# A change to a kernel

A Trainium2 kernel in raw Bass. Each change is traced through the code before it is run; then its result is given, and at the end why.

## The inputs

From the reference program:

~~~python
kernel_name = 'mk_lm_tower_d4_tok_ids256_r4_7a4506'
~~~

The reference program's inputs, by name, type and shape:

~~~text
x: int32 [64, 256]
itok_BS_0_255: int32 [64, 256]
itok_BS_0_511: int32 [64, 256]
itok_BS_0_127: int32 [64, 256]
itok_BS_0_63: int32 [64, 256]
itok_BS_0_3: int32 [64, 256]
L0_tok_E_et: float32 [64, 16]
L0_tok_E_fc: float32 [64, 16]
L0_tok_E_sc: float32 [128, 16]
L0_tok_E_of: float32 [128, 16]
L0_tok_E_tt: float32 [64, 16]
L0_tok_E_rc: float32 [4, 16]
L0_tok_W: float32 [64, 96]
L0_tok_b: float32 [64]
L0_tok_gamma: float32 [64]
L0_tok_beta: float32 [64]
L0_attn_Wq: float32 [64, 64]
L0_attn_Wk: float32 [64, 64]
L0_ffn_gamma: float32 [64]
L0_ffn_beta: float32 [64]
L0_ffn_Wr: float32 [64, 8]
L0_ffn_br: float32 [8]
L0_ffn_W1: float32 [8, 64, 128]
L0_ffn_b1: float32 [8, 128]
L0_ffn_W2: float32 [8, 128, 64]
L0_ffn_b2: float32 [8, 64]
L1_attn_w_qkv: float32 [64, 192]
L1_attn_b_qkv: float32 [192]
L1_attn_w_proj: float32 [64, 64]
L1_attn_b_proj: float32 [64]
L1_ffn_Wr: float32 [64, 8]
L1_ffn_br: float32 [8]
L1_ffn_W1: float32 [8, 64, 128]
L1_ffn_b1: float32 [8, 128]
L1_ffn_W2: float32 [8, 128, 64]
L1_ffn_b2: float32 [8, 64]
L1_ffn_gamma: float32 [64]
L1_ffn_beta: float32 [64]
L2_attn_WQ: float32 [64, 512]
L2_attn_WK: float32 [64, 512]
L2_attn_WV: float32 [64, 512]
L2_attn_Wout: float32 [512, 64]
L2_attn_bout: float32 [64]
L2_ffn_W_gat: float32 [64, 16]
L2_ffn_att_src: float32 [4, 4]
L2_ffn_att_dst: float32 [4, 4]
L2_ffn_b_gat: float32 [16]
L2_ffn_ln_gamma: float32 [16]
L2_ffn_ln_beta: float32 [16]
L2_ffn_W1: float32 [4, 64, 128]
L2_ffn_b1: float32 [4, 128]
L2_ffn_W2: float32 [4, 128, 64]
L2_ffn_b2: float32 [4, 64]
L2_ffn_edge_index: int32 [2, 262144]
L3_attn_w_qkv: float32 [64, 192]
L3_attn_w_proj: float32 [64, 64]
L3_attn_b_proj: float32 [64]
L3_attn_slopes: float32 [8]
L3_ffn_gate_w: float32 [64, 16]
L3_ffn_gate_b: float32 [16]
L3_ffn_w1: float32 [16, 64, 128]
L3_ffn_w2: float32 [16, 64, 128]
L3_ffn_w3: float32 [16, 128, 64]
~~~

## The kernel

This version passes the check below. Parts that the changes do not touch are left out, as marked.

~~~python
from contextlib import ExitStack
import concourse.bass as bass
from concourse import mybir
F32 = mybir.dt.float32
BF16 = mybir.dt.bfloat16
F16 = mybir.dt.float16
F32R = mybir.dt.float32r
I32 = mybir.dt.int32
ACT = mybir.ActivationFunctionType
ALU = mybir.AluOpType
AX = mybir.AxisListType
ds = bass.ds
P = 128
D = 64
B, S = 64, 256
TOKENS = B * S
TILES = TOKENS // P
TPB = S // P
BIG = 1e30
def bc(ap, axis, n):
    shape = list(ap.shape)
    shape.insert(axis, n)
    return ap.unsqueeze(axis).broadcast_to(shape)
# ... lines 24 to 26 left out
def chain(eng, sem, i=0, per=0, base=0):
    n = [0]
    def link(ins):
        n[0] += 1
        ins.then_inc(sem, 1)
        eng.wait_ge(sem, base + i * per + n[0])
    link.count = n
    return link
class Stage:
    def __init__(self, nc, name):
        self.nc, self.name = nc, name
# ... lines 38 to 41 left out
    def sb(self, name, shape, dt=F32):
        return self.ctx.enter_context(self.nc.sbuf_tensor(f"{self.name}_{name}", shape, dt))
    def ps(self, name, shape, dt=F32):
        return self.ctx.enter_context(self.nc.psum_tensor(f"{self.name}_{name}", shape, dt))
    def sem(self, name):
        s = self.nc.alloc_semaphore(f"{self.name}_{name}")
        self.sems.append(s)
        return s
# ... lines 50 to 57 left out
        made = st.sem("made")
# ... lines 59 to 90 left out
        scale = st.sb("scale", [D, 1])
# ... lines 92 to 96 left out
        parts = st.sb("parts", [P, NG, 3, D], BF16)
        lane_in = st.sb("lane_in", [P, 2])
        sel = st.sb("sel", [6, NG, P], BF16)
        spread = st.sb("spread", [P, 2, NG, 512], BF16)
        hot = st.sb("hot", [P, 2, NG, 512], BF16)
        bias = st.sb("bias", [P, D])
# ... lines 103 to 105 left out
        cleared, loaded, own = st.sem("cleared"), st.sem("loaded"), st.sem("vec_own")
        ids_in, ids_cast = st.sem("ids_in"), st.sem("ids_cast")
        sel_ready = st.sem("sel_ready")
        pe_prep, prep_read = st.sem("pe_prep"), st.sem("prep_read")
        abs_sum, weff = st.sem("abs_sum"), st.sem("weff")
        spread_full, spread_moved, hot_full, z_full, z_read, parts_ready = (
            st.sem(n) for n in ("spread_full", "spread_moved", "hot_full", "z_full", "z_read", "parts_ready"))
# ... lines 113 to 116 left out
            def _(sp):
                sp.dma_start(w[:], W).then_inc(loaded, 16)
                sp.dma_start(bias[:], b.partition_broadcast(P)).then_inc(loaded, 16)
                sp.wait_ge(cleared, 1)
                for n, grp in enumerate(groups):
                    for m, k in enumerate(grp):
                        sp.dma_start(eg[64 * m:64 * m + V[k], n, EMB * k:EMB * (k + 1)], tables[k]).then_inc(loaded, 16)
# ... lines 124 to 253 left out
        mean, var, std, rstd, gap = (st.sb(n, [P, TILES]) for n in ("mean", "var", "std", "rstd", "gap"))
# ... lines 255 to 258 left out
        params, own = st.sem("params"), st.sem("vec_own")
        var_ready, std_ready = st.sem("var_ready"), st.sem("std_ready")
        normed, turned, evacuated, kept = (st.sem(n) for n in ("normed", "turned", "evacuated", "kept"))
# ... lines 262 to 266 left out
                def _(sp):
                    for c in range(2 * NI):
                        sp.wait_ge(evacuated, 4 + 2 * (c + 1))
                        s = slice(c * HT * P, (c + 1) * HT * P)
                        sp.dma_start(g.XT[D:P, s], g.XT[0:D, s]).then_inc(doubled_in, 16)
                    sp.wait_ge(doubled_in, 16 * 2 * NI)
# ... lines 273 to 371 left out
    ones = doubled or constant
# ... lines 373 to 376 left out
        mean, var, std, rstd, shift, gap = (st.sb(n, [P, TILES]) for n in ("mean", "var", "std", "rstd", "shift", "gap"))
# ... lines 378 to 380 left out
        params, own, ones_made, pool_own = (st.sem(n) for n in ("params", "vec_own", "ones_made", "pool_own"))
        var_ready, std_ready, scaled = st.sem("var_ready"), st.sem("std_ready"), st.sem("scaled")
# ... lines 383 to 562 left out
    rev = st.sb("rev", [n, E])
    v1, v2, r, w1, w2 = (st.sb(x, [n, N]) for x in ("v1", "v2", "r", "w1", "w2"))
    made = st.sem("rev_made")
# ... lines 566 to 593 left out
def route(nc, g, name, Wr, br, E, ahead, probs=False):
    with Stage(nc, name) as st:
        lg, gt = st.sb("L", [P, TILES, E]), st.sb("G", [P, TILES, E])
        L, G = lg[:], gt[:]
        w = st.sb("w", [P, E])
        bias = st.sb("bias", [P, E])
# ... lines 600 to 603 left out
        loaded, own, part_full = st.sem("loaded"), st.sem("vec_own"), st.sem("part_full")
        if probs:
            rsum, mx = st.sb("rsum", [P, TILES]), st.sb("mx", [P, TILES])
            shifted, exped = st.sem("shifted"), st.sem("exped")
        hot, tmp = g.X[:, :, 0:E], g.X[:, :, E:2 * E]
        gates = GateSplit(nc, g, st, E, tmp)
# ... lines 610 to 612 left out
            def _(sp):
                sp.dma_start(w[0:D, :], Wr).then_inc(loaded, 16)
                sp.dma_start(w[D:P, :], Wr).then_inc(loaded, 16)
                sp.dma_start(bias[:], br.partition_broadcast(P)).then_inc(loaded, 16)
                ahead.sync(sp)
# ... lines 618 to 650 left out
            def _(pool):
                parts["pool"](pool)
                gates.gpsimd()
                ahead.gpsimd(pool)
            @block.scalar
            def _(act):
                if probs:
                    act.wait_ge(shifted, 1)
                    nc.scalar.activation(L, L, ACT.Exp).then_inc(exped, 1)
                else:
                    parts["act"](act)
                gates.scalar(act)
class GateSplit:
    def __init__(self, nc, g, st, E, scratch):
        self.nc, self.g, self.E = nc, g, E
        self.g3 = g.GT[:, TOKENS // 2:].rearrange("p (t c) -> p t c", c=D)
        self.rest = scratch
        self.pt = [st.ps(f"gt{k}", [P, 8 * P], BF16) for k in range(2)]
        self.split, self.turned, self.moved, self.zeroed = (
            st.sem(n) for n in ("gates_split", "gates_turned", "gates_moved", "gates_zeroed"))
    def gpsimd(self):
        self.nc.gpsimd.memset(self.g.GT[:, TOKENS // 2:].bitcast(F32), 0.0).then_inc(self.zeroed, 1)
    def vector(self, eng, link, G):
        v, E = self.nc.vector, self.E
# ... lines 675 to 690 left out
    def scalar(self, act):
        for c in range(TILES // 16):
            act.wait_ge(self.turned, c + 1)
            self.nc.scalar.copy(self.g.GT[:, c * 8 * P:(c + 1) * 8 * P], self.pt[c % 2][:]).then_inc(self.moved, 1)
def ratio_steps(nc, v, link, st, L, G, E, hot, tmp):
    N = L.shape[1]
    rev = st.sb("rev", [P, E])
    best, r, total = (st.sb(x, [P, N]) for x in ("best", "r", "total"))
    made = st.sem("rev_made")
    v.wait_ge(made, 1)
    for turn in range(2):
# ... lines 702 to 720 left out
class ExpertTables:
    def __init__(self, nc, st, W1, W2, b1=None, b2=None, Wg=None):
        E, _, F = W1.shape
        self.nc, self.E, self.F, self.gated = nc, E, F, Wg is not None
# ... lines 725 to 727 left out
        self.w2 = st.sb("w2", [F, E, D])
        self.b1s, self.b2f = (None, None) if self.gated else (st.sb("b1", [F, E]), st.sb("b2f", [P, D]))
        self.pick = st.sb("pick", [P, E, P], BF16)
        self.loaded, self.cleared, self.picked = st.sem("loaded"), st.sem("cleared"), st.sem("picked")
        self.LOADS = 5 if self.gated else 10
    def sync(self, sp):
        W1, W2, b1, b2, Wg = self.sources
        E, halves, loaded = self.E, (slice(0, D), slice(D, P)), self.loaded
        for half in halves:
# ... lines 737 to 754 left out
        done = 0
        for base in (0, D):
# ... lines 757 to 761 left out
def experts(nc, g, name, tables, target=None, hide=0, measure=False):
    E, F, gated = tables.E, tables.F, tables.gated
    U = 512
    NB = TOKENS // (2 * U)
    NU = NB * E
    SLOTS = 1 if gated else 2
    w1, wg, w2, b1s, b2f, pick, LOADS = (tables.w1, tables.wg, tables.w2, tables.b1s, tables.b2f, tables.pick, tables.LOADS)
    loaded, picked = tables.loaded, tables.picked
    halves = [slice(0, D), slice(D, P)]
    with Stage(nc, name) as st:
# ... lines 772 to 775 left out
        hid = st.sb("hid", [F, 2, 2, U])
        yT = st.sb("yT", [P, U])
        hp = [st.ps(f"hp{s}", [F, 2, U]) for s in range(SLOTS)]
        h2 = st.ps("h2", [F, 2, U]) if gated else None
        gp = st.ps("gp", [F, 2, U])
        yp = st.ps("yp", [P, U])
        yt = st.ps("yt", [P, U])
        own = st.sem("vec_own")
        hp_full, h2_full, gp_full, act_done, product_ready, hid_full, hid_used = (
            st.sem(n) for n in ("hp_full", "h2_full", "gp_full", "act_done", "product_ready", "hid_full", "hid_used"))
        y_moved, y_turned, y_added, b2_ready = (st.sem(n) for n in ("y_moved", "y_turned", "y_added", "b2_ready"))
        with nc.Block() as block:
            @block.sync
            def _(sp):
                for _ in range(hide):
                    g.order.sync(sp)
            @block.tensor
            def _(pe):
# ... lines 794 to 797 left out
                def hidden(u, w, bank):
                    i, e = divmod(u, E)
                    for odd, half in enumerate(halves):
                        m = nc.tensor.matmul(bank[:, odd, :], w[half, e, :], g.XT[half, i * U:(i + 1) * U], start=True, stop=True)
                    return m
# ... lines 803 to 831 left out
                def turn_back(i):
# ... lines 833 to 856 left out
            def _(act):
                act.wait_ge(loaded, 16 * LOADS)
                def move_y(i):
                    act.wait_ge(hid_used, (i + 1) * E)
                    if i:
                        act.wait_ge(y_turned, i)
                    nc.scalar.copy(yT[:], yp[:]).then_inc(y_moved, 1)
                for u in range(NU):
                    i, e = divmod(u, E)
                    act.wait_ge(hp_full, u + 1)
                    if u >= 2:
                        act.wait_ge(hid_full, u - 1)
                    if gated:
                        nc.scalar.activation(act_out[:, u % 2], hp[u % SLOTS][:], ACT.Silu).then_inc(act_done, 1)
                    else:
                        nc.scalar.activation(act_out[:, u % 2], hp[u % SLOTS][:], ACT.Gelu, bias=b1s[:, e:e + 1]).then_inc(act_done, 1)
# ... lines 873 to 876 left out
            def _(v):
                link = chain(v, own)
                v.wait_ge(loaded, 16 * LOADS)
                if not gated:
                    nc.vector.tensor_copy(b2s[0][:], b2f[:]).then_inc(b2_ready, 1)
                    v.wait_ge(b2_ready, 1)
                    link(nc.vector.tensor_tensor(rest[:], b2f[:], b2s[0][:], ALU.subtract))
                    nc.vector.tensor_copy(b2s[1][:], rest[:]).then_inc(b2_ready, 1)
                    v.wait_ge(b2_ready, 2)
                    link(nc.vector.tensor_tensor(rest[:], rest[:], b2s[1][:], ALU.subtract))
                    nc.vector.tensor_copy(b2s[2][:], rest[:]).then_inc(b2_ready, 1)
                def add(i):
                    v.wait_ge(y_turned, i + 1)
                    h = target[:, 8 * i:8 * i + 8, :].rearrange("p t d -> p (t d)")
                    nc.vector.tensor_tensor(h, h, yt[:], ALU.add).then_inc(y_added, 1)
                def moments(i):
                    v.wait_ge(y_added, i + 1)
# ... lines 894 to 896 left out
                for u in range(NU):
# ... lines 898 to 906 left out
                    nc.vector.tensor_tensor(hid[:, u % 2], act_out[:, u % 2], gp[:], ALU.mult).then_inc(hid_full, 1)
# ... lines 908 to 917 left out
def allocate(nc, ctx):
    g = Shared()
    def sb(name, shape, dt=F32):
        return ctx.enter_context(nc.sbuf_tensor(name, shape, dt))
    g.H = sb("H", [P, TILES, D])
    g.X = sb("X", [P, TILES, D])
    g.part_room = nc.alloc_sbuf_tensor_at("part_room", [P, TOKENS // 4], F32R, offset=nc.sbuf_base - TOKENS * D * 4 // P)
    g.XT = sb("XT", [P, TOKENS])
    g.GT = sb("GT", [P, TOKENS], BF16)
    g.hot_room = nc.alloc_sbuf_tensor_at("hot_room", [P, 4 * 1024], F32R, offset=nc.sbuf_base - 2 * TOKENS + 12 * 1024)
    g.ident, g.ones = sb("ident", [P, P]), sb("ones", [P, P])
    g.identb = sb("identb", [P, P], BF16)
    g.stats = sb("stats", [P, TILES, 6])
    g.eps, g.lane = sb("eps", [P, 1]), sb("lane", [P, 1])
    return g
def store(nc, g, out):
    with Stage(nc, "store") as st:
        stored = st.sem("stored")
        o = out.rearrange("b (j p) d -> p (b j) d", p=P)
        with nc.Block() as block:
            @block.sync
            def _(sp):
                for q in range(4):
# ... lines 941 to 947 stand in the diff
    with Stage(nc, "attx") as kept:
        xs = kept.sb("xs", [P, TILES, W])
        layernorm(nc, g, "ln_a0", g.H, keep=xs[:, :, 0:D], transposed=True, packed=True,
                  room=g.X[:, 0:TILES // 4, :].rearrange("p (k t) d -> p k t d", k=2))
        with Stage(nc, "atta") as st:
            wq, wk = st.sb("wq", [D, 2, D]), st.sb("wk", [D, D])
            M = st.sb("M", [P, 2, D])
            tT = st.sb("tT", [P, 2, S])
            prob, probT = (g.X[:].rearrange("p t d -> p (t d)")[:, n * 2 * TPB * S:(n + 1) * 2 * TPB * S].rearrange(
                "p (k a s) -> p k a s", k=2, a=TPB) for n in range(2))
            mx, nm = st.sb("mx", [P, 2, TPB]), st.sb("nm", [P, 2, TPB])
            rr = st.sb("rr", [P, 2, TPB])
            s_p = [st.ps(f"s_p{k}", [P, TPB, 512]) for k in range(2)]
            t_p = st.ps("t_p", [P, TPB, 512])
            pt, op = st.ps("pt", [P, TPB, S]), st.ps("op", [P, 512])
# ... lines 963 to 966 left out
            sums = op[:, 0:TPB * W].rearrange("p (a c) -> p a c", c=W)
            def score_region(b):
                return s_p[b % 2][:, :, 0:S].rearrange("p a (q k) -> p a q k", q=TPB)
            with nc.Block() as block:
                @block.sync
                def _(sp):
# ... lines 973 to 978 stand in the diff
                def _(pool):
                    nc.gpsimd.memset(xs[:, :, D:W], 1.0).then_inc(ones_set, 1)
                @block.tensor
                def _(pe):
                    pe.wait_ge(loaded, 48)
                    nc.tensor.matmul(op[:, 0:D], wq[:].rearrange("e n d -> e (n d)"), wk[:], start=True, stop=True).then_inc(M_made, 1)
                    pe.wait_ge(M_ready, 2)
                    pe.wait_ge(ones_set, 1)
                    def half_x(b, a):
                        return g.XT[halves[a], b * P:(b + 1) * P]
# ... lines 989 to 1004 left out
                    def turn(b):
# ... lines 1006 to 1085 left out
def attn2(nc, g, q, I):
    turned_norm(nc, g, "ln_ac", g.H, doubled=True)
    HEADS = 8
    HP = HEADS // 2
    NB = 4
    scale = float((D / HEADS) ** -0.5)
    halves = [slice(0, D), slice(D, P)]
    with Stage(nc, "attc") as st:
# ... lines 1094 to 1106 left out
        mx, nm, rs, lnv, r = (st.sb(n, [P, 2, 2, HP, TPB]) for n in ("mx", "nm", "rs", "lnv", "r"))
# ... lines 1108 to 1112 left out
        op, small = st.ps("op", [P, 512]), st.ps("small", [P, 512])
# ... lines 1114 to 1343 left out
                def add(b):
                    v.wait_ge(o_turned, b + 1)
                    h = g.H[:, b * TPB:(b + 1) * TPB, :].rearrange("p a d -> p (a d)")
                    vec.tensor_tensor(h, h, ott, ALU.add).then_inc(h_added, 1)
# ... lines 1348 to 1375 left out
def attn1(nc, g, I):
    turned_norm(nc, g, "ln_attb", g.H, constant=True)
    HEADS, DH, NEIGHBOURS = 8, 8, 31
    SETS, GROUPS, ROWS = 2, 4, 32
    NB = 4
    AHEAD = 2
    ONES = 2 * DH
    scale = float(DH ** -0.5)
    halves = [slice(0, D), slice(D, P)]
    lanes = [slice(ROWS * c, ROWS * c + ROWS) for c in range(GROUPS)]
    with Stage(nc, "attb") as st:
        w, first_row, bias = st.sb("w", [P, 3 * D]), st.sb("first_row", [P, 3 * D]), st.sb("bias", [P, 3 * D])
# ... lines 1388 to 1396 left out
        mx = st.sb("mx", [P, 2, 2, SETS, GROUPS])
        rows = st.sb("rows", [2 * HEADS, 2, P])
        total, o = st.sb("total", [P, 2, P]), st.sb("o", [P, 2, 2, P])
        oT = st.sb("oT", [P, 2, S])
        r1, r2 = st.ps("r1", [P, GROUPS, 512]), st.ps("r2", [P, GROUPS, 512])
        scores_p = r1[:].rearrange("p c (u s k) -> p c u s k", u=2, s=SETS)
        turned_p = r2[:].rearrange("p c (u s k) -> p c u s k", u=2, s=SETS)
# ... lines 1404 to 1601 left out
                def add(b):
                    if b % 8 == 0:
                        v.wait_ge(biased, b // 8 + 1)
                    h = g.H[:, b * TPB:(b + 1) * TPB, :].rearrange("p a d -> p (a d)")
                    return vec.tensor_tensor(h, h, add_p, ALU.add)
# ... lines 1607 to 1623 left out
def attn3(nc, g, I):
    turned_norm(nc, g, "ln_attd", g.H, known=True)
    HEADS, DH = 8, 8
    SETS, GROUPS, ROWS = 2, 4, 32
    NB = 4
    halves = [slice(0, D), slice(D, P)]
    lanes = [slice(ROWS * c, ROWS * c + ROWS) for c in range(GROUPS)]
    with Stage(nc, "attd") as st:
        w = st.sb("w", [P, 3 * D])
        both = st.sb("both", [P, 3 * D])
# ... lines 1634 to 1648 left out
        r1, r2 = st.ps("r1", [P, GROUPS, 512]), st.ps("r2", [P, GROUPS, 512])
# ... lines 1650 to 1659 left out
        LOADS = 16 * 4 + 16 * HEADS
        with nc.Block() as block:
# ... lines 1662 to 1673 left out
            def _(pool):
# ... lines 1675 to 1680 left out
                nc.gpsimd.affine_select(out=decay[:], in_=decay[:], compare_op=ALU.is_ge, fill=0.0, base=0,
                                        pattern=[[0, GROUPS], [0, SETS], [1, P]], channel_multiplier=-1).then_inc(decay_ready, 1)
# ... lines 1683 to 1755 left out
            def _(act):
# ... lines 1757 to 1770 left out
                m.then_inc(exped, 1)
                nc.scalar.activation(kdec[:], tmp8[:], ACT.Exp).then_inc(exped, 1)
                for s in range(SETS):
                    m = nc.scalar.activation(qdec[:, s, :], pos[:], ACT.Exp, scale=nslope_p[:, s:s + 1])
                m.then_inc(exped, 1)
# ... lines 1776 to 1781 left out
            def _(v):
# ... lines 1783 to 1794 left out
                vec.tensor_copy(both[halves[1], 2 * D:3 * D], w[halves[1], 2 * D:3 * D]).then_inc(ready, 1)
                vec.tensor_scalar(nslope[:], nslope[:], -1.0, None, ALU.mult).then_inc(tabs, 1)
                v.wait_ge(made, 3)
# ... lines 1798 to 1803 left out
                vec.reduce_sum(nslope_p[:], mine[:], AX.X).then_inc(tabs, 1)
                v.wait_ge(exped, 3)
# ... lines 1806 to 1820 left out
                def add(b):
                    if b % 8 == 0:
                        v.wait_ge(biased, b // 8 + 1)
                    h = g.H[:, b * TPB:(b + 1) * TPB, :].rearrange("p a d -> p (a d)")
                    return vec.tensor_tensor(h, h, add_p, ALU.add)
# ... lines 1826 to 1830 left out
                def decay_queries(b):
                    v.wait_ge(qk_moved, b + 1)
                    vec.tensor_tensor(qd[:, b % NB], q[:, b % NB, :, P:S], qdec[:], ALU.mult).then_inc(qd_ready, 1)
                for i in range(-1, B + 2):
# ... lines 1835 to 1839 left out
                    if 0 <= i < B:
                        m = move_state(i)
                    if 0 <= i - 2 < B:
                        m = add(i - 2)
                    m.then_inc(misc_read, 1)
                    if i + 1 < B:
                        decay_queries(i + 1)
# ... lines 1847 to 1933 stand in the diff
ROW = EDGES // P
KEY_BASE = 0x20000000
NODE_BITS = 14
LOW = TOKENS - 1
SAMPLES = 32
HIDDEN = {'atta': 64, 'expa': 128, 'attb': 64, 'expb': 125}
class EdgeOrder:
    def __init__(self, nc, g, q, st):
        self.nc, self.g, self.q = nc, g, q
        rooms = [g.XT[:, TOKENS // 2 + n * ROW:TOKENS // 2 + (n + 1) * ROW] for n in range(3)]
        self.bufs, self.other = rooms[0:2], rooms[2]
        self.plus, self.minus, self.turn = st.sb("plus", [P, 8]), st.sb("minus", [P, 8]), st.sb("turn", [P, 6])
        self.lane_i, self.bits = st.sb("lane_i", [P, 1], I32), st.sb("bits", [P, 1], I32)
        self.node, self.lane, self.block, self.start = (st.sb(n, [P, TILES]) for n in ("node", "lane", "block", "start"))
        self.index = st.sb("index", [P, TILES], I32)
        self.stepped, self.loaded, self.signs_own = st.sem("stepped"), st.sem("edges_in"), st.sem("signs_own")
        self.swapped = [st.sem(f"swapped{h}") for h in range(2)]
        self.gathered = [st.sem(f"gathered{k}") for k in range(2)]
# ... lines 1952 to 1975 left out
        self.at = {"vector": 0, "sync": 0}
# ... lines 1977 to 1986 left out
    def load(self, sp, edges):
        rows = edges.rearrange("two (p f) -> two p f", p=P)
        sp.dma_start(self.bufs[0].bitcast(I32), rows[0]).then_inc(self.loaded, 16)
        sp.dma_start(self.other.bitcast(I32), rows[1]).then_inc(self.loaded, 16)
    def signs(self, v):
        vec = self.nc.vector
        link = chain(v, self.signs_own)
# ... lines 1994 to 2002 left out
        vec, n = self.nc.vector, self.at["vector"]
# ... lines 2004 to 2062 left out
    def search(self, pool):
        gp, g = self.nc.gpsimd, self.g
        C = 16
        chunks = TILES // C
        done = [0]
# ... lines 2068 to 2074 left out
        def look(table, width, turn, counts):
            rooms = [x[:, 0:C * width].rearrange("p (c w) -> p c w", w=width) for x in places]
            def fetch(n):
                for c in range(n * C, (n + 1) * C):
                    gp.indirect_dma_start(out=rooms[n % 2][:, c - n * C, :], out_offset=None, in_=table,
                                          in_offset=bass.IndirectOffsetOnAxis(ap=self.index[:, c:c + 1], axis=0)
# ... lines 2081 to 2109 left out
TAB = CH + HEADS2
ST = 2 * HEADS2 + CH
class Gat:
    def __init__(self, nc, g, ctx):
        def sb(name, shape, dt=F32):
            return ctx.enter_context(nc.sbuf_tensor("gat_" + name, shape, dt))
# ... lines 2116 to 2132 left out
        self.table = ctx.enter_context(nc.sbuf_tensor("gat_table", [P, TILES, TAB], F32))
# ... lines 2134 to 2142 left out
        parts = st.sb("parts", [P, 2])
        count, hot, tri = st.sb("count", [P, P]), st.sb("hot", [P, 2, P]), st.sb("tri", [P, P])
        iota = st.sb("iota", [P, P])
        tot, ones = st.sb("tot", [P, TILES]), st.sb("ones", [P, TILES])
        count_p, sums_p = st.ps("count_p", [P, P]), st.ps("sums_p", [P, 2, TILES])
        made, own, floats, sampled, hot_ready, counted, copied, summed = (
            st.sem(n) for n in ("made", "vec_own", "floats", "sampled", "hot_ready", "counted", "copied", "summed"))
# ... lines 2150 to 2152 left out
            def _(pool):
                nc.gpsimd.iota(iota[:], pattern=[[1, P]], base=0, channel_multiplier=0,
                               allow_small_or_imprecise_dtypes=True).then_inc(made, 1)
                nc.gpsimd.memset(tri[:], 1.0).then_inc(made, 1)
                pool.wait_ge(made, 2)
                nc.gpsimd.affine_select(out=tri[:], in_=tri[:], compare_op=ALU.is_gt, fill=0.0, base=0,
                                        pattern=[[1, P]], channel_multiplier=-1).then_inc(made, 1)
            @block.sync
            def _(sp):
                sp.dma_start(q.t_keys, keys).then_inc(order.stored, 16)
                sp.wait_ge(floats, 1)
                sp.dma_start(q.t_blocks.rearrange("(p n) w -> p (n w)", p=P), spare).then_inc(order.stored, 16)
                sp.wait_ge(sampled, 1)
                sp.dma_start(q.t_samples, samples[:]).then_inc(order.stored, 16)
            @block.tensor
            def _(pe):
                pe.wait_ge(hot_ready, 2)
                nc.tensor.matmul(count_p[:], hot[:, 0, :], hot[:, 1, :], start=True, stop=True).then_inc(counted, 1)
                pe.wait_ge(copied, 1)
                pe.wait_ge(made, 3)
                nc.tensor.matmul(sums_p[:, 0, :], g.ones[:], count[:], start=True, stop=True)
                nc.tensor.matmul(sums_p[:, 1, :], tri[:], count[:], start=True, stop=True).then_inc(summed, 1)
# ... lines 2175 to 2206 left out
        own, shift_ready, shifted, ends_ready, ends_out = (
            st.sem(n) for n in ("vec_own", "shift_ready", "shifted", "ends_ready", "ends_out"))
# ... lines 2209 to 2211 left out
            def _(sp):
                sp.wait_ge(ends_ready, 1)
                with nc.allow_non_contiguous_dma(reason="two columns, turned"):
                    sp.dma_start(q.t_edge_dst.rearrange("two p -> p two"), ends[:]).then_inc(ends_out, 16)
                sp.wait_ge(ends_out, 16)
            @block.tensor
            def _(pe):
                pe.wait_ge(shift_ready, 1)
                nc.tensor.matmul(next_p[:], shift[:], start[:], start=True, stop=False)
                nc.tensor.matmul(next_p[:], wrap[:], later[:], start=False, stop=True).then_inc(shifted, 1)
# ... lines 2222 to 2254 left out
GROUPS, PER_GROUP = 7, 4
# ... lines 2256 to 2258 left out
BLOCKS = 4
# ... lines 2260 to 2271 left out
        self.table = q.t_place
# ... lines 2273 to 2275 left out
    def vector(self, v):
        vec = self.nc.vector
        whole = self.whole.bitcast(I32)
        vec.tensor_scalar(whole.rearrange("p (n c) -> p n c", c=ON_PE), self.src, LOW_BITS, None,
                          ALU.logical_shift_right).then_inc(self.split, 1)
        v.wait_ge(self.split, 1)
        vec.tensor_copy(self.place, whole).then_inc(self.placed, 1)
    def tensor(self, pe):
        pe.wait_ge(self.placed, 1)
        for n, (at, width) in enumerate(self.blocks):
            m = self.nc.tensor.transpose(self.pt[0:width, n * P:(n + 1) * P], self.place[:, at:at + width], self.g.ident[:])
        m.then_inc(self.places_turned, 1)
    def scalar(self, act):
        act.wait_ge(self.places_turned, 1)
        full, (_, width) = len(self.blocks) - 1, self.blocks[-1]
        for a, b, rows in ((0, 512, P), (512, full * P, P), (full * P, (full + 1) * P, width)):
            if b > a:
                m = self.nc.scalar.copy(self.turned[0:rows, a:b], self.pt[0:rows, a:b])
        m.then_inc(self.places_moved, 1)
    def sync(self, sp):
        full, (at, width) = len(self.blocks) - 1, self.blocks[-1]
        sp.wait_ge(self.places_moved, 1)
        sp.dma_start(self.table[0:at, :].rearrange("(b c) e -> c b e", c=P),
                     self.turned[:, 0:full * P].rearrange("p (b e) -> p b e", e=P)).then_inc(self.places_out, 16)
        sp.dma_start(self.table[at:at + width, :], self.turned[0:width, full * P:]).then_inc(self.places_out, 16)
# ... lines 2301 to 2340 left out
            def _(pe):
                pe.wait_ge(loaded, 64)
                for t in range(TILES):
                    half, c = slice(D * (t % 2), D * (t % 2) + D), t // 2
                    m = nc.tensor.matmul(hp[:, t % 2, c, :], g.XT[half, c * P:(c + 1) * P], w[half, :], start=True, stop=True)
                m.then_inc(full, 1)
                places.tensor(pe)
            @block.scalar
            def _(act):
                places.scalar(act)
# ... lines 2351 to 2389 left out
    def __init__(self, st, parts, C, decay=None, reset=None):
        self.C = C
        self.diff = st.sb("diff", [parts, 2, C, HEADS2])
        self.reset = st.sb("reset", [parts, C]) if reset is None else reset
        self.decay = st.sb("decay", [parts, C, HEADS2]) if decay is None else decay
        self.addend = st.sb("addend", [parts, C, HEADS2 + CH])
# ... lines 2396 to 2760 left out
            def _(act):
                act.wait_ge(diff_ready, 1)
                nc.scalar.activation(soft.diff[:], soft.diff[:], ACT.Exp).then_inc(exped, 1)
                act.wait_ge(diff_ready, 2)
                nc.scalar.activation(weight[:], weight[:], ACT.Exp).then_inc(weighed, 1)
# ... lines 2766 to 2801 left out
def node_gates(nc, g, q, b_gat, gamma, beta, ahead):
    E = 4
    GROUPS = 4
    GT = TILES // GROUPS
    with Stage(nc, "gates") as st:
# ... lines 2807 to 2813 left out
        mean = st.sb("mean", [P, TILES])
        L, G = (st.sb(n, [P, TILES, E]) for n in ("L", "G"))
        hot, tmp = (g.XT[:, at:at + TILES * E].rearrange("p (t e) -> p t e", e=E) for at in (TOKENS // 2, TOKENS // 2 + TILES * E))
        own, loaded, diff_ready, exped, var_ready, std_ready = (
            st.sem(n) for n in ("vec_own", "loaded", "diff_ready", "exped", "var_ready", "std_ready"))
        gathered = [st.sem(f"gathered{n}") for n in range(GROUPS)]
        gates = GateSplit(nc, g, st, E, tmp[:])
        with nc.Block() as block:
            parts = {}
            @block.sync
            def _(sp):
                for n, t in enumerate((b_gat, gamma, beta)):
                    sp.dma_start(params[:, n, :], t.partition_broadcast(P)).then_inc(loaded, 16)
                ahead.sync(sp)
            @block.vector
            def _(v):
# ... lines 2830 to 2834 left out
                for n in range(GROUPS):
                    s = slice(n * GT, (n + 1) * GT)
                    v.wait_ge(gathered[n], 16 * GT)
                    link(vec.tensor_tensor(m[:, s], run[:, s, 0:HEADS2], own_e[:, s], ALU.max))
                    vec.tensor_tensor(diff[:, n, 0], run[:, s, 0:HEADS2], m[:, s], ALU.subtract)
                    vec.tensor_tensor(diff[:, n, 1], own_e[:, s], m[:, s], ALU.subtract).then_inc(diff_ready, 1)
                    v.wait_ge(exped, n + 1)
# ... lines 2842 to 2857 left out
                    done = vec.reduce_sum(mean[:, s], part[:, s], AX.X)
                    link(done) if n + 1 < GROUPS else done.then_inc(var_ready, 1)
# ... lines 2860 to 2870 left out
            def _(act):
                for n in range(GROUPS):
                    act.wait_ge(diff_ready, n + 1)
                    nc.scalar.activation(diff[:, n], diff[:, n], ACT.Exp).then_inc(exped, 1)
                act.wait_ge(var_ready, 1)
                nc.scalar.activation(mean[:], mean[:], ACT.Sqrt, bias=g.eps[:], scale=1.0 / CH).then_inc(std_ready, 1)
# ... lines 2877 to 2879 left out
            def _(pool):
                for t in range(TILES):
                    nc.gpsimd.indirect_dma_start(
                        out=run[:, t, :], out_offset=None, in_=q.t_state,
                        in_offset=bass.IndirectOffsetOnAxis(ap=q.end_row[:, t:t + 1], axis=0)).then_inc(gathered[t // GT], 16)
# ... lines 2885 to 2888 left out
            def _(pe):
                gates.tensor(pe)
def ffn2(nc, g, q, I):
    turned_norm(nc, g, "ln_f2", g.H, known=True)
    with Stage(nc, "expc_in") as kept:
        tables = ExpertTables(nc, kept, I["L2_ffn_W1"], I["L2_ffn_W2"], I["L2_ffn_b1"], I["L2_ffn_b2"])
        with ExitStack() as ctx:
            q.tables(nc, ctx)
# ... lines 2897 to 2899 left out
            node_gates(nc, g, q, I["L2_ffn_b_gat"], I["L2_ffn_ln_gamma"], I["L2_ffn_ln_beta"], ahead=tables)
        experts(nc, g, "expc", tables, target=g.H, measure=True)
def forward(nc, g, I, out):
    ids = [I[k] for k in ("x", "itok_BS_0_255", "itok_BS_0_511", "itok_BS_0_127", "itok_BS_0_63", "itok_BS_0_3")]
    tables = [I["L0_tok_E_" + k] for k in ("et", "fc", "sc", "of", "tt", "rc")]
    with ExitStack() as ctx:
        q = Gat(nc, g, ctx)
        with Stage(nc, "order") as st:
            g.order = EdgeOrder(nc, g, q, st)
# ... lines 2909 to 2922 stand in the diff
    attn3(nc, g, I)
    turned_norm(nc, g, "ln_f3", g.H, known=True)
    with Stage(nc, "expd_in") as kept:
        tables_d = ExpertTables(nc, kept, I["L3_ffn_w1"], I["L3_ffn_w3"], Wg=I["L3_ffn_w2"])
        route(nc, g, "routd", I["L3_ffn_gate_w"], I["L3_ffn_gate_b"], 16, probs=True, ahead=tables_d)
        experts(nc, g, "expd", tables_d, target=g.H)
# ... lines 2929 to 2957 left out
~~~

## The check

Each version is built for the chip and then run in the instruction-level simulator with its race detector on. The run must end, and the outputs must be finite and agree with the reference within bounds. A version can fail by a data race, a semaphore race, a deadlock, NaN or inf, wrong values, a read of memory that it has not written, or a refusal by the build. The simulator fills memory that was never written with NaN and refuses most reads of bytes that still belong to an earlier tile.

## Change 1, to the kernel above

~~~diff
--- before.py
+++ after.py
@@ -941,7 +941,7 @@
                     t = slice(q * TILES // 4, (q + 1) * TILES // 4)
                     sp.dma_start(o[:, t, :], g.H[:, t, :]).then_inc(stored, 16)
                 sp.wait_ge(stored, 64)
-def attn0(nc, g, I):
+def attn0(nc, g, I, pairs):
     scale = D ** -0.5
     halves = [slice(0, D), slice(D, P)]
     W = D + 1
@@ -973,6 +973,7 @@
                     for n in range(2):
                         sp.dma_start(wq[:, n, :], I["L0_attn_Wq"]).then_inc(loaded, 16)
                     sp.dma_start(wk[:], I["L0_attn_Wk"]).then_inc(loaded, 16)
+                    pairs.sync(sp)
                     for _ in range(HIDDEN["atta"]):
                         g.order.sync(sp)
                 @block.gpsimd
@@ -1847,87 +1848,226 @@
                     if 0 <= i - 3:
                         moments(i - 3)
                 link(moments(B - 1))
-def route_sequences(nc, g, name, Wr, br, E, ahead):
+PAIR = 2 * (2 * D + D)
+class PairTable:
+    def __init__(self, nc, st, W1, W2):
+        self.E = E = W1.shape[0]
+        self.W1, self.W2 = W1, W2
+        self.table = nc.dram_tensor("expert_pairs", [E * E * P, PAIR], F32).ap()
+        self.built = st.sem("pairs_built")
+        self.BUILDS = 6 * E
+    def sync(self, sp):
+        E = self.E
+        rows = self.table.rearrange("(a c p) (s f) -> a c p s f", a=E, c=E, s=2)
+        for e in range(E):
+            for half in range(2):
+                d = slice(half * D, half * D + D)
+                source = bc(self.W1[e], 1, E)
+                sp.dma_start(rows[e, :, d, 0, 0:P].rearrange("c d f -> d c f"), source).then_inc(self.built, 16)
+                sp.dma_start(rows[:, e, d, 1, 0:P].rearrange("a d f -> d a f"), source).then_inc(self.built, 16)
+            source = bc(self.W2[e], 1, E)
+            sp.dma_start(rows[e, :, :, 0, P:P + D].rearrange("c p f -> p c f"), source).then_inc(self.built, 16)
+            sp.dma_start(rows[:, e, :, 1, P:P + D].rearrange("a p f -> p a f"), source).then_inc(self.built, 16)
+def sequence_experts(nc, g, name, pairs, Wr, br, b1, b2, target, hide):
+    E = pairs.E
+    NB, NH = 6, 3
+    SLOT_RATE = -(-hide // B)
     capacity = float(-(-TOKENS * 5 // (4 * E)))
+    halves = [slice(0, D), slice(D, P)]
     with Stage(nc, name) as st:
         w, bias = st.sb("w", [P, E]), st.sb("bias", [B, E])
+        b1s, b2s = st.sb("b1", [E, P]), st.sb("b2", [E, 2, D])
+        rev = st.sb("rev", [B, E])
         mean = st.sb("mean", [P, B])
-        rw, load, hot, tmp, gt = (st.sb(n, [B, 1, E]) for n in ("rw", "load", "hot", "tmp", "gt"))
-        mx, rs = st.sb("mx", [B, 1]), st.sb("rs", [B, 1])
-        diag = st.sb("diag", [B, B, E])
-        G = st.sb("G", [P, TILES, E])
-        rest = st.sb("rest", [P, TILES, E])
-        small = st.ps("small", [P, 2, E])
-        spread = st.ps("spread", [P, B, E])
-        loaded, own = st.sem("loaded"), st.sem("vec_own")
-        mean_ready, product, probs_ready, diag_ready = (st.sem(n) for n in ("mean_ready", "product", "probs_ready", "diag_ready"))
-        shifted, exped = st.sem("shifted"), st.sem("exped")
-        gates = GateSplit(nc, g, st, E, rest[:])
+        rw, load, tmp = (st.sb(n, [B, 1, E]) for n in ("rw", "load", "tmp"))
+        hots = st.sb("hots", [B, 3, E])
+        mx, rs, best1, best2, r1, r2, w2e = (st.sb(n, [B, 1]) for n in ("mx", "rs", "best1", "best2", "r1", "r2", "w2e"))
+        vals, diag = st.sb("vals", [B, 3]), st.sb("diag", [B, 3, B])
+        idx = st.sb("idx", [P, B], I32)
+        hotT, sel = st.sb("hotT", [E, 3, B]), st.sb("sel", [P, 3, B])
+        chosen = st.sb("chosen", [P, NB, PAIR])
+        hid = st.sb("hid", [P, NH, 2, S])
+        yT = st.sb("yT", [P, 2, P])
+        spread, misc = st.ps("spread", [P, 3, B]), st.ps("misc", [P, 512])
+        small = misc[:, 0:2 * E].rearrange("p (n e) -> p n e", n=2)
+        turned_p = misc[0:E, 128:128 + 3 * B].rearrange("e (n b) -> e n b", n=3)
+        sel_p = misc[:, 320:320 + 3 * B]
+        hp = [st.ps(f"hp{n}", [P, 2, 512]) for n in range(2)]
+        yp, yt = [st.ps("yp", [P, 512]), misc], st.ps("yt", [P, 512])
+        names = ("loaded", "made", "own", "mean_ready", "product", "probs_ready", "shifted", "exped", "gap_ready", "gap_exped",
+                 "vals_ready", "spread_full", "hots_turned", "idx_ready", "hotT_ready", "sel_full", "sel_ready",
+                 "scaled", "hp_full", "hid_full", "used", "y_moved", "y_turned", "y_added")
+        (loaded, made, own, mean_ready, product, probs_ready, shifted, exped, gap_ready, gap_exped,
+         vals_ready, spread_full, hots_turned, idx_ready, hotT_ready, sel_full, sel_ready,
+         scaled, hp_full, hid_full, used, y_moved, y_turned, y_added) = (st.sem(n) for n in names)
+        gathered = [st.sem(f"gathered{n}") for n in range(NB)]
         with nc.Block() as block:
-            parts = {}
             @block.sync
             def _(sp):
-                sp.dma_start(w[0:D, :], Wr).then_inc(loaded, 16)
-                sp.dma_start(w[D:P, :], Wr).then_inc(loaded, 16)
+                for half in halves:
+                    sp.dma_start(w[half, :], Wr).then_inc(loaded, 16)
                 sp.dma_start(bias[:], br.partition_broadcast(B)).then_inc(loaded, 16)
-                ahead.sync(sp)
+                sp.dma_start(b1s[:], b1).then_inc(loaded, 16)
+                for n in range(2):
+                    sp.dma_start(b2s[:, n, :], b2).then_inc(loaded, 16)
+                for _ in range(hide):
+                    g.order.sync(sp)
+            @block.gpsimd
+            def _(pool):
+                nc.gpsimd.iota(rev[:], pattern=[[-1, E]], base=E, channel_multiplier=0,
+                               allow_small_or_imprecise_dtypes=True).then_inc(made, 1)
+                pool.wait_ge(pairs.built, 16 * pairs.BUILDS)
+                pool.wait_ge(idx_ready, 1)
+                for b in range(B):
+                    if b >= NB:
+                        pool.wait_ge(used, b - NB + 1)
+                    nc.gpsimd.indirect_dma_start(
+                        out=chosen[:, b % NB, :], out_offset=None, in_=pairs.table,
+                        in_offset=bass.IndirectOffsetOnAxis(ap=idx[:, b:b + 1], axis=0)).then_inc(gathered[b % NB], 16)
             @block.tensor
             def _(pe):
-                pe.wait_ge(loaded, 48)
+                pe.wait_ge(loaded, 96)
                 pe.wait_ge(mean_ready, 1)
                 nc.tensor.matmul(small[0:B, 0, :], mean[:], w[:], start=True, stop=True).then_inc(product, 1)
                 pe.wait_ge(probs_ready, 1)
                 nc.tensor.matmul(small[0:B, 1, :], g.ones[0:B, 0:B], rw[:, 0, :], start=True, stop=True).then_inc(product, 1)
-                pe.wait_ge(diag_ready, 1)
-                nc.tensor.matmul(spread[:], g.ones[0:B, :], diag[:], start=True, stop=True).then_inc(product, 1)
-                gates.tensor(pe)
-            @block.vector
-            def _(v):
-                link = chain(v, own)
-                def softmax(turn):
-                    link(nc.vector.tensor_reduce(mx[:], rw[:], AX.XY, ALU.max))
-                    nc.vector.tensor_scalar(rw[:], rw[:], mx[:], None, ALU.subtract).then_inc(shifted, 1)
-                    v.wait_ge(exped, turn)
-                    link(nc.vector.tensor_reduce(rs[:], rw[:], AX.XY, ALU.add))
-                    link(nc.vector.reciprocal(rs[:], rs[:]))
-                link(nc.vector.reduce_sum(mean[:], g.XT[:, 0:TOKENS // 2].rearrange("d (b q) -> d b q", q=P), AX.X))
-                nc.vector.tensor_scalar(mean[:], mean[:], 1.0 / S, None, ALU.mult).then_inc(mean_ready, 1)
-                v.wait_ge(loaded, 48)
-                v.wait_ge(product, 1)
-                link(nc.vector.tensor_tensor(rw[:, 0, :], small[0:B, 0, :], bias[:], ALU.add))
-                softmax(1)
-                nc.vector.tensor_scalar(rw[:], rw[:], rs[:], None, ALU.mult).then_inc(probs_ready, 1)
-                v.wait_ge(product, 2)
-                link(nc.vector.tensor_scalar(load[:, 0, :], small[0:B, 1, :], float(S), None, ALU.mult))
-                link(nc.vector.reciprocal(load[:], load[:]))
-                link(nc.vector.tensor_scalar(load[:], load[:], capacity, 1.0, ALU.mult, ALU.min))
-                link(nc.vector.tensor_tensor(rw[:], rw[:], load[:], ALU.mult))
-                softmax(2)
-                link(nc.vector.tensor_scalar(rw[:], rw[:], rs[:], None, ALU.mult))
-                vec, parts["pool"], parts["act"] = top2_steps(nc, v, link, st, rw[:], gt[:], E, hot[:], tmp[:])
-                vec()
-                nc.vector.tensor_tensor(diag[:], bc(g.ident[0:B, 0:B], 2, E), bc(gt[:, 0, :], 1, B), ALU.mult).then_inc(diag_ready, 1)
-                v.wait_ge(product, 3)
-                link(nc.vector.tensor_copy(G[:].rearrange("p (b a) e -> p b a e", a=TPB), bc(spread[:], 2, TPB)))
-                gates.vector(v, link, G[:])
-            @block.gpsimd
-            def _(pool):
-                parts["pool"](pool)
-                gates.gpsimd()
-                ahead.gpsimd(pool)
+                pe.wait_ge(vals_ready, 1)
+                nc.tensor.matmul(spread[:], g.ones[0:B, :], diag[:], start=True, stop=True).then_inc(spread_full, 1)
+                for n in range(3):
+                    m = nc.tensor.transpose(turned_p[:, n, :], hots[:, n, :], g.ident[0:B, 0:B])
+                m.then_inc(hots_turned, 1)
+                pe.wait_ge(hotT_ready, 1)
+                nc.tensor.matmul(sel_p[:, 0:2 * B], b1s[:], hotT[:, 0:2, :], start=True, stop=True)
+                nc.tensor.matmul(sel_p[:, 2 * B:], b2s[:].rearrange("e n d -> e (n d)"), hotT[:, 2, :],
+                                 start=True, stop=True).then_inc(sel_full, 1)
+                def hidden(b):
+                    pe.wait_ge(gathered[b % NB], 16 * (b // NB + 1))
+                    if b >= 2:
+                        pe.wait_ge(hid_full, b - 1)
+                    for e in range(2):
+                        for a, half in enumerate(halves):
+                            m = nc.tensor.matmul(hp[b % 2][:, a, e * P:(e + 1) * P], chosen[half, b % NB, e * 3 * D:e * 3 * D + P],
+                                                 g.XT[half, b * P:(b + 1) * P], start=True, stop=True)
+                    m.then_inc(hp_full, 1)
+                def out(b):
+                    pe.wait_ge(hid_full, b + 1)
+                    pe.wait_ge(scaled, b + 1)
+                    if b == 0:
+                        pe.wait_ge(sel_ready, 1)
+                    if b >= 2:
+                        pe.wait_ge(y_moved, b - 1)
+                    for e in range(2):
+                        for a, half in enumerate(halves):
+                            m = nc.tensor.matmul(yp[b % 2][half, 0:P], chosen[:, b % NB, e * 3 * D + P:(e + 1) * 3 * D],
+                                                 hid[:, b % NH, e, a * P:(a + 1) * P], start=e == 0, stop=e == 1)
+                    m.then_inc(used, 1)
+                def turn_back(b):
+                    pe.wait_ge(y_moved, b + 1)
+                    if b:
+                        pe.wait_ge(y_added, b)
+                    nc.tensor.transpose(yt[:, 0:P], yT[:, b % 2, :], g.ident[:]).then_inc(y_turned, 1)
+                for i in range(B + 3):
+                    if i < B:
+                        hidden(i)
+                    if 0 <= i - 2 < B:
+                        out(i - 2)
+                    if 0 <= i - 3:
+                        turn_back(i - 3)
             @block.scalar
             def _(act):
                 for turn in range(2):
                     act.wait_ge(shifted, turn + 1)
                     nc.scalar.activation(rw[:], rw[:], ACT.Exp).then_inc(exped, 1)
-                parts["act"](act)
-                gates.scalar(act)
-def ffn1(nc, g, q, I):
+                act.wait_ge(gap_ready, 1)
+                nc.scalar.activation(w2e[:], best2[:], ACT.Exp).then_inc(gap_exped, 1)
+                act.wait_ge(sel_ready, 1)
+                def hide_units(b):
+                    act.wait_ge(hp_full, b + 1)
+                    if b >= NH:
+                        act.wait_ge(used, b - NH + 1)
+                    for e in range(2):
+                        m = nc.scalar.activation(hid[:, b % NH, e, :].rearrange("p (a t) -> p a t", a=TPB), hp[b % 2][:, :, e * P:(e + 1) * P], ACT.Gelu, bias=sel[:, e, b:b + 1])
+                    m.then_inc(hid_full, 1)
+                def move_y(b):
+                    act.wait_ge(used, b + 1)
+                    if b >= 2:
+                        act.wait_ge(y_turned, b - 1)
+                    nc.scalar.activation(yT[:, b % 2, :], yp[b % 2][:, 0:P], ACT.Identity, bias=sel[:, 2, b:b + 1]).then_inc(y_moved, 1)
+                for i in range(B + 2):
+                    if i < B:
+                        hide_units(i)
+                    if 0 <= i - 2:
+                        move_y(i - 2)
+            @block.vector
+            def _(v):
+                vec = nc.vector
+                link = chain(v, own)
+                def softmax(turn):
+                    link(vec.tensor_reduce(mx[:], rw[:], AX.XY, ALU.max))
+                    vec.tensor_scalar(rw[:], rw[:], mx[:], None, ALU.subtract).then_inc(shifted, 1)
+                    v.wait_ge(exped, turn)
+                    link(vec.tensor_reduce(rs[:], rw[:], AX.XY, ALU.add))
+                    link(vec.reciprocal(rs[:], rs[:]))
+                link(vec.reduce_sum(mean[:], g.XT[:, 0:TOKENS // 2].rearrange("d (b q) -> d b q", q=P), AX.X))
+                vec.tensor_scalar(mean[:], mean[:], 1.0 / S, None, ALU.mult).then_inc(mean_ready, 1)
+                v.wait_ge(loaded, 96)
+                v.wait_ge(product, 1)
+                link(vec.tensor_tensor(rw[:, 0, :], small[0:B, 0, :], bias[:], ALU.add))
+                softmax(1)
+                vec.tensor_scalar(rw[:], rw[:], rs[:], None, ALU.mult).then_inc(probs_ready, 1)
+                v.wait_ge(product, 2)
+                link(vec.tensor_scalar(load[:, 0, :], small[0:B, 1, :], float(S), None, ALU.mult))
+                link(vec.reciprocal(load[:], load[:]))
+                link(vec.tensor_scalar(load[:], load[:], capacity, 1.0, ALU.mult, ALU.min))
+                link(vec.tensor_tensor(rw[:], rw[:], load[:], ALU.mult))
+                softmax(2)
+                link(vec.tensor_scalar(rw[:], rw[:], rs[:], None, ALU.mult))
+                v.wait_ge(made, 1)
+                for n, (best, r) in enumerate(((best1, r1), (best2, r2))):
+                    link(vec.tensor_reduce(best[:], rw[:], AX.XY, ALU.max))
+                    link(vec.tensor_scalar(tmp[:], rw[:], best[:], None, ALU.is_equal))
+                    link(vec.tensor_tensor(tmp[:, 0, :], tmp[:, 0, :], rev[:], ALU.mult))
+                    link(vec.tensor_reduce(r[:], tmp[:], AX.XY, ALU.max))
+                    link(vec.tensor_scalar(hots[:, n, :], rev[:], r[:], None, ALU.is_equal))
+                    if n == 0:
+                        link(vec.scalar_tensor_tensor(rw[:, 0, :], hots[:, 0, :], -3e38, rw[:, 0, :], ALU.mult, ALU.add))
+                vec.tensor_tensor(best2[:], best2[:], best1[:], ALU.subtract).then_inc(gap_ready, 1)
+                link(vec.tensor_scalar(vals[:, 0:1], r1[:], -float(E), float(E * E + E), ALU.mult, ALU.add))
+                link(vec.tensor_tensor(vals[:, 0:1], vals[:, 0:1], r2[:], ALU.subtract))
+                v.wait_ge(gap_exped, 1)
+                link(vec.tensor_scalar(vals[:, 1:2], w2e[:], 1.0, None, ALU.add))
+                link(vec.reciprocal(vals[:, 1:2], vals[:, 1:2]))
+                link(vec.tensor_tensor(vals[:, 2:3], w2e[:], vals[:, 1:2], ALU.mult))
+                link(vec.tensor_scalar(hots[:, 2, :], hots[:, 0, :], vals[:, 1:2], None, ALU.mult))
+                link(vec.scalar_tensor_tensor(hots[:, 2, :], hots[:, 1, :], vals[:, 2:3], hots[:, 2, :], ALU.mult, ALU.add))
+                vec.tensor_tensor(diag[:], bc(g.ident[0:B, 0:B], 1, 3), bc(vals[:], 2, B), ALU.mult).then_inc(vals_ready, 1)
+                v.wait_ge(spread_full, 1)
+                vec.tensor_scalar(idx[:], spread[:, 0, :], float(P), g.lane[:], ALU.mult, ALU.add).then_inc(idx_ready, 1)
+                v.wait_ge(hots_turned, 1)
+                vec.tensor_copy(hotT[:], turned_p).then_inc(hotT_ready, 1)
+                v.wait_ge(sel_full, 1)
+                vec.tensor_copy(sel[:].rearrange("p n b -> p (n b)"), sel_p).then_inc(sel_ready, 1)
+                def scale(b):
+                    v.wait_ge(gathered[b % NB], 16 * (b // NB + 1))
+                    w2 = chosen[:, b % NB, :].rearrange("p (s f) -> p s f", s=2)[:, :, P:]
+                    vec.tensor_tensor(w2, w2, bc(spread[:, 1:3, b], 2, D), ALU.mult).then_inc(scaled, 1)
+                def add(b):
+                    v.wait_ge(y_turned, b + 1)
+                    x = target[:, TPB * b:TPB * b + TPB, :].rearrange("p a d -> p (a d)")
+                    vec.tensor_tensor(x, x, yt[:, 0:P], ALU.add).then_inc(y_added, 1)
+                done = 0
+                for i in range(B + 3):
+                    if i < B:
+                        scale(i)
+                    while done < hide and done < (i + 1) * SLOT_RATE:
+                        g.order.vector(v)
+                        done += 1
+                    if 0 <= i - 3:
+                        add(i - 3)
+                v.wait_ge(y_added, B)
+def ffn1(nc, g, q, pairs, I):
     turned_norm(nc, g, "ln_f1", g.H, keep=g.X)
-    with Stage(nc, "expb_in") as kept:
-        tables = ExpertTables(nc, kept, I["L1_ffn_W1"], I["L1_ffn_W2"], I["L1_ffn_b1"], I["L1_ffn_b2"])
-        route_sequences(nc, g, "routb", I["L1_ffn_Wr"], I["L1_ffn_br"], 8, ahead=tables)
-        experts(nc, g, "expb", tables, target=g.X, hide=HIDDEN["expb"])
+    sequence_experts(nc, g, "expb", pairs, I["L1_ffn_Wr"], I["L1_ffn_br"], I["L1_ffn_b1"], I["L1_ffn_b2"], g.X, HIDDEN["expb"])
     lane_of_nodes(nc, g, q, g.order)
     layernorm(nc, g, "ln_out1", g.X, I["L1_ffn_gamma"], I["L1_ffn_beta"], add=g.H, drained=(g.order.stored, 48))
 EDGES = 262144
@@ -2909,14 +3049,15 @@
             constants(nc, g)
             embed(nc, g, ids, tables, I["L0_tok_W"], I["L0_tok_b"])
             layernorm(nc, g, "ln_tok", g.H, I["L0_tok_gamma"], I["L0_tok_beta"], keep=g.H, edges=I["L2_ffn_edge_index"])
-            attn0(nc, g, I)
+            pairs = PairTable(nc, st, I["L1_ffn_W1"], I["L1_ffn_W2"])
+            attn0(nc, g, I, pairs)
             turned_norm(nc, g, "ln_in0", g.H, again=(I["L0_ffn_gamma"], I["L0_ffn_beta"]))
             with Stage(nc, "expa_in") as kept:
                 tables_a = ExpertTables(nc, kept, I["L0_ffn_W1"], I["L0_ffn_W2"], I["L0_ffn_b1"], I["L0_ffn_b2"])
                 route(nc, g, "routa", I["L0_ffn_Wr"], I["L0_ffn_br"], 8, ahead=tables_a)
                 experts(nc, g, "expa", tables_a, target=g.H, hide=HIDDEN["expa"])
             attn1(nc, g, I)
-            ffn1(nc, g, q, I)
+            ffn1(nc, g, q, pairs, I)
             attn2(nc, g, q, I)
             locate_runs(nc, g, q, g.order)
         ffn2(nc, g, q, I)
~~~

### Trace

1. Hunks in order.
 - `attn0` gains `pairs`.
 - Its SP queue gains `pairs.sync(sp)`.
 - `PairTable` adds the DRAM table `expert_pairs` [8192, 384] and the semaphore `pairs_built`.
 - `route_sequences` is replaced by `sequence_experts`: six-slot `chosen`, three-slot `hid`, two-slot `yT`, PSUM `spread`, `misc`, `hp0`, `hp1`, `yp`, `yt`, 24 named semaphores and `gathered[0..5]`.
 - `ffn1` loses `ExpertTables`, route and `experts`.
 - `forward` makes `pairs` in the "order" stage.

2. Is the whole table written? `rows` is viewed as a, c, p, s, f with f = 192. For each e, two halves write W1 into p 0..63 and 64..127, columns 0:128, with s=0 for a=e and s=1 for c=e. W2 goes into columns 128:192 of each. Every (a, c, p, s) row gets 128 + 64 = 192 floats, and no destination element is named twice. Shapes: `"c d f -> d c f"` gives [64, 8, 128], and `bc(self.W1[e], 1, E)` gives [64, 8, 128]; for W2 both sides are [128, 8, 64]. This takes F = 128, which the removed tables' shapes allow. Repeating the source is harmless by the Trainium skill's DMA page. The last dimension is contiguous.

3. Are the builds complete before the gather? Six DMAs for each of 8 experts make 48 increments, 768 in all. `pool.wait_ge(pairs.built, 16 * pairs.BUILDS)` waits for 768, the full total, so a mixture of completions cannot satisfy it early. `pairs_built` belongs to the still-open "order" stage. The SP insert does not touch `loaded`, so the 48 waited for in `attn0` stands.

4. PSUM room: `spread` is 768 bytes, one bank; `misc` one; `hp` two of two; `yp` one; `yt` one. The sum with whole banks is 1+1+4+1+1 = 8 of 8. Could `spread` push `misc` across a bank? The replaced code placed a [P, 2, E] tensor before a full-bank matmul target and ran, so small tensors take whole banks. It fits exactly. SBUF: `chosen` 9216 bytes and `hid` 6144 are the big ones, while the old gates, expert tables and their buffers go away; growth is not a concern.

5. Routing head. Loads: two for `w`, one each for `bias` and `b1s`, two for `b2s`: 6 × 16 = 96, as waited. `small` occupies columns 0:16 of `misc`, `turned_p` 128:320, `sel_p` 320:512. Does PE write `misc` while VectorE reads it? Product 2 follows `probs_ready`, after the linked read of product 1. The transposes follow `vals_ready`, after the load read. The `sel_p` matmuls follow `hotT_ready`, after the `turned_p` copy. `out(1)` overwrites `misc` only after `pe.wait_ge(sel_ready, 1)` at b=0. Each hand-over is waited.

6. Top-2 arithmetic. `rev` is 8..1, so r = 8 - i. `vals[:, 0]` = 72 - 8(8 - i1) - (8 - i2) = 8·i1 + i2. The index is that times 128 plus `g.lane`, at most 8191 if `g.lane` holds the partition number; its fill is among the lines left out. Weights are 1/(1+x) and x/(1+x) with x = exp(best2 - best1). After masking, `rw` is about -3e38, finite. Slot s=0 holds i1 and s=1 holds i2, matching `spread[:, 1:3, b]`. Same-engine read-after-write is covered by `link` or by a named wait; the skill's VectorE page requires that. `best2` is only read by ScalarE afterwards.

7. Operand shapes. `diag` is [64, 3, 64] and `spread` [128, 3, 64]. Transposing `hots[:, n, :]` [64, 8] gives [8, 64], matching `turned_p[:, n, :]`. The bias matmul has output [128, 128] against moving `hotT[:, 0:2, :]` of [8, 2, 64]: equal sizes, different rank. Could the builder refuse? The moving data is 128 contiguous elements and the instruction takes patterns; the printed code does not settle a rank check, so a small doubt stays. `scale` has one PSUM input, in1, and one SBUF input, which the PSUM page permits. GpSimd touches no PSUM.

8. `chosen` ring. Gather b waits `used` ≥ b-5. b=6: `used` ≥ 1, so `out(0)` is done; that matmul follows `hidden(0)` in PE order and had waited `scaled` ≥ 1. b=63: `used` ≥ 58, meaning `out(57)`, same slot 3. One DMA is in flight per `gathered` semaphore, and waits are 16, 32, ...; b=63 waits 16·11 = 176. Does `scale(b)` race with `hidden(b)`? It writes columns 128:192 and 320:384; `hidden` reads 0:128 and 192:320. Disjoint bytes.

9. `hp` and `hid`. `hidden(2)` waits `hid_full` ≥ 1 before reusing `hp[0]`. `hide_units(3)` waits `used` ≥ 1 before overwriting `hid` slot 0. At b=63: `hid_full` ≥ 62 and `used` ≥ 61, that is `out(60)`, slot 0, the slot of 63. Row halves a=0 and a=1 write banks `hp[..][:, 0]` and `[:, 1]`, so different row tiles never share a bank.

10. Accumulation in `yp`: e=0 starts on partitions 0..63 and on 64..127, then e=1 adds to each. Two groups are open in one bank; does the second start clear the first? The PSUM page says clearing is per bank × written quadrants; the halves are quadrants 0-1 and 2-3. Both are K=128, so no distinct row tiles. This closes.

11. Output path. `out(2)` waits `y_moved` ≥ 1, freeing `yp[0]`. `move_y(2)` waits `y_turned` ≥ 1, freeing `yT[0]`. `turn_back(1)` waits `y_added` ≥ 1, freeing `yt`. Transposed columns are (a d), added to `target[:, 2b:2b+2, :]`, agreeing with XT's halves as in `half_x`.

12. Deadlock? PE at i=5: `hidden(5)` needs gather 5 (free) and `hid_full` ≥ 4. `hide_units(3)` needs `used` ≥ 1, from `out(0)` at i=2. `out(3)` needs `scaled` ≥ 4 and `y_moved` ≥ 2. `move_y(1)` comes in ACT trip 3, after `hide_units(3)`. `turn_back(2)` needs `move_y(2)`, in ACT trip 4 after `hide_units(4)`, whose `hidden(4)` was issued at i=4, and `add(1)`, in VectorE trip 4, after `scale(4)`. All precede. Tail i=66: `turn_back(63)` needs `y_added` ≥ 63, from `add(62)` at trip 65. No cycle.

13. Hidden sort: SP issues 125 order steps; VectorE does ceil(125/64) = 2 per trip, 124 after trip 61 and the last in trip 62. Counts agree and remain the old 125. XT reads stop at column 64·128 = 8192, below the EdgeOrder buffers. The final wait is `y_added` ≥ 64.

14. Removed writers: GT and `pick` are no longer filled here. `GateSplit.gpsimd` zeroes half of GT in each later use and `GateSplit.scalar` copies the other half, so no printed reader depends on the removed fill. The name tuple has 24 entries on both sides.

15. No fault was found. The riskiest new access is the refill of `chosen` while PE and VectorE still use the slot; `pool.wait_ge(used, b - NB + 1)` closes it through `out`'s wait on `scaled`. Remaining doubts are a builder's shape check on the bias matmul and the unseen fill of `g.lane`. The forecast is a pass.

Verdict before the run: it passes the check (chance of passing: 77 in 100).

### Result

The version passed the check. It also gave the right result on a Trainium2 chip.

## Why change 1 passed

A near version failed with a data race:

~~~text
PsumBankConflict: PSUM bank conflict (core 0): PE WRITE(expb_hp0) and the earlier PE WRITE(expb_hp0) both use PSUM bank 2, partitions 0-31, and nothing orders them: the earlier instruction is PE instruction #7476 and engine PE is only synchronized with PE instructions through #7473. PSUM collision: two Tensor Engine matmuls from different row tiles (stationary operands at SBUF partitions 0 and 64, tiling mode 64x128) write the same PSUM bank quadrant (partitions 0-127 and 0-127) without ordering. The PE array runs different row tiles of one tiling mode concurrently; on trn2 this is NRT error 1004 (PSUM_COLLISION) at 4 or more fp32 columns per matmul and silently wrong sums at 1-2 columns.
[cut]
~~~

From that version to this one (the hunks that bear on the fault; 3 others are left out):

~~~diff
--- before.py
+++ after.py
@@ -1893,6 +1893,6 @@
         turned_p = misc[0:E, 128:128 + 3 * B].rearrange("e (n b) -> e n b", n=3)
         sel_p = misc[:, 320:320 + 3 * B]
-        hp = [st.ps(f"hp{n}", [P, 2, S]) for n in range(2)]
-        yp, yt = ([st.ps(f"{m}{n}", [P, 512]) for n in range(2)] for m in ("yp", "yt"))
+        hp = [st.ps(f"hp{n}", [P, 2, 512]) for n in range(2)]
+        yp, yt = [st.ps("yp", [P, 512]), misc], st.ps("yt", [P, 512])
         names = ("loaded", "made", "own", "mean_ready", "product", "probs_ready", "shifted", "exped", "gap_ready", "gap_exped",
                  "vals_ready", "spread_full", "hots_turned", "idx_ready", "hotT_ready", "sel_full", "sel_ready",
@@ -1947,5 +1947,5 @@
                     for e in range(2):
                         for a, half in enumerate(halves):
-                            m = nc.tensor.matmul(hp[b % 2][:, e, a * P:(a + 1) * P], chosen[half, b % NB, e * 3 * D:e * 3 * D + P],
+                            m = nc.tensor.matmul(hp[b % 2][:, a, e * P:(e + 1) * P], chosen[half, b % NB, e * 3 * D:e * 3 * D + P],
                                                  g.XT[half, b * P:(b + 1) * P], start=True, stop=True)
                     m.then_inc(hp_full, 1)
@@ -1985,5 +1987,5 @@
                         act.wait_ge(used, b - NH + 1)
                     for e in range(2):
-                        m = nc.scalar.activation(hid[:, b % NH, e, :], hp[b % 2][:, e, :], ACT.Gelu, bias=sel[:, e, b:b + 1])
+                        m = nc.scalar.activation(hid[:, b % NH, e, :].rearrange("p (a t) -> p a t", a=TPB), hp[b % 2][:, :, e * P:(e + 1) * P], ACT.Gelu, bias=sel[:, e, b:b + 1])
                     m.then_inc(hid_full, 1)
                 def move_y(b):
~~~

The easiest place to break was `hidden(b)`: its halves use stationary rows at SBUF partitions 0 and 64, two row tiles that the PE array may run at once.

The near version declared `hp` as `[P, 2, S]`, 2 × 256 × 4 = 2048 bytes, one bank, and wrote `hp[b % 2][:, e, a * P:(a + 1) * P]`. Both halves landed in that bank, and no wait stands between the two matmuls. The message says so: `expb_hp0`, bank 2, stationary partitions 0 and 64, unordered. Likely the pair is a=0 and a=1 of one `hidden` call.

The rule is in the message and in the Trainium skill's PSUM page: different row tiles may not write one bank at the same time, and software must keep them apart.

This version declares `[P, 2, 512]`, two banks, and `hp[b % 2][:, a, e * P:(e + 1) * P]` lets `a` choose the bank. Each bank now sees one row tile; the two values of `e` share it in disjoint columns and in queue order. The second `start=True` clears only bits, and no group accumulates across it. ScalarE reads `hp[b % 2][:, :, e * P:(e + 1) * P]`, matching the new layout. Four `hp` banks fit because `yt` became single and `yp[1]` became `misc`: eight banks in all.

The trace in hindsight. The forecast was right. Step 9 decided it: `a=0` and `a=1` go to different banks, "so different row tiles never share a bank". It gave one sentence to the place where the near version failed, and step 15 named the `chosen` refill as riskier, yet the reason was the true one.



Step 4's inference that a small PSUM tensor takes a whole bank agrees with the message: `expb_hp0` stands at bank 2, behind `spread` and `misc`. The pass settles step 7's doubt about the bias matmul's operand ranks, and for this run the fill of `g.lane`. Steps 6 and 14 rested partly on left-out lines. The chip's right result is a run of its own, apart from the simulator's.

To carry over. When a change runs matmuls of one tiling mode, with nothing ordering them, with separate outputs on the same PSUM partitions from stationary operands at SBUF partitions 0 and 64, compute each output's PSUM bank in bytes and check that the row-tile index, not the other loop index, selects the bank.
